# A change to a kernel

A Trainium2 kernel in raw Bass. Each change is traced through the code before it is run; then its result is given, and at the end why.

## The inputs

The reference program's inputs, by name, type and shape:

~~~text
x: float32 [3125, 256]
src: int32 [50000]
dst: int32 [50000]
edge_attr_64: float32 [50000, 64]
L0_gnn_W1: float32 [256, 256]
L0_gnn_b1: float32 [256]
L0_gnn_W2: float32 [256, 256]
L0_gnn_b2: float32 [256]
L0_gnn_W3: float32 [256, 256]
L0_gnn_b3: float32 [256]
L1_gnn_Wv: float32 [256, 256]
L1_gnn_bv: float32 [256]
L1_gnn_wq: float32 [256]
L1_gnn_bq: float32 []
L1_gnn_wk: float32 [256]
L1_gnn_bk: float32 []
L2_gnn_eps: float32 []
L2_gnn_ee_w1: float32 [64, 256]
L2_gnn_ee_b1: float32 [256]
L2_gnn_ee_w2: float32 [256, 256]
L2_gnn_ee_b2: float32 [256]
L2_gnn_w1: float32 [256, 1024]
L2_gnn_b1: float32 [1024]
L2_gnn_g1: float32 [1024]
L2_gnn_be1: float32 [1024]
L2_gnn_w2: float32 [1024, 1024]
L2_gnn_b2: float32 [1024]
L2_gnn_g2: float32 [1024]
L2_gnn_be2: float32 [1024]
L2_gnn_w3: float32 [1024, 256]
L2_gnn_b3: float32 [256]
L2_gnn_bn_g: float32 [256]
L2_gnn_bn_b: float32 [256]
L3_gnn_W1: float32 [256, 256]
L3_gnn_a1_src: float32 [256]
L3_gnn_a1_dst: float32 [256]
L3_gnn_b1: float32 [256]
L3_gnn_W2: float32 [256, 256]
L3_gnn_a2_src: float32 [256]
L3_gnn_a2_dst: float32 [256]
L3_gnn_b2: float32 [256]
~~~

## The kernel

This version passes the check below. Parts that the changes do not touch are left out, as marked.

~~~python
import numpy as np
from contextlib import ExitStack
import concourse.bass as bass
from concourse import mybir
F32 = mybir.dt.float32
F16 = mybir.dt.float16
BF16 = mybir.dt.bfloat16
I32 = mybir.dt.int32
ALU = mybir.AluOpType
ACT = mybir.ActivationFunctionType
AX = mybir.AxisListType
N, D, E, EDIM, HID = 3125, 256, 50000, 64, 1024
P = 125
NB = N // P
NPAIR = E // (2 * P)
PAD = 128
LO = 2048.0
BIG = 1e30
LN_EPS = 1e-5
SLOPE = 0.2
GB = 5
NG = NB // GB
CENTER = 1562
# ... lines 24 to 26 left out
def sb_of(nc, ctx):
    return lambda name, shape, dt: ctx.enter_context(nc.sbuf_tensor(name, shape, dt))
def sem_of(nc, ctx):
    def sem(name):
        TAKEN.append(nc.alloc_semaphore(name))
        return TAKEN[-1]
    return sem
# ... lines 34 to 37 left out
def row_bcast(vec, parts, n):
    return bass.AP(vec.tensor, vec.offset, [[0, parts], [1, n]])
def stage_windows(nc, k, dst):
    with ExitStack() as ctx:
        sb, sem = sb_of(nc, ctx), sem_of(nc, ctx)
        H = NPAIR // 2
# ... lines 44 to 55 left out
        s_in, s_tab, s_diag, s_row, s_win, s_out = (sem(x) for x in (
            "w_in", "w_tables", "w_diag", "w_rows", "w_windows", "w_out"))
        rows = k.ps[0:NB, 0, 0:4 * H].rearrange("p (s h) -> p s h", s=4)
        with nc.Block() as block:
            @block.sync
            def _(sp):
# ... lines 62 to 65 left out
                sp.dma_start(k.windows[:], k.windows_dram.rearrange("b s -> (b s)")[None, :]).then_inc(s_out, 16)
                sp.wait_ge(s_out, 32)
            @block.gpsimd
            def _(pool):
                pool.memset(k.src_iota[:], 9999.0)
                pool.drain()
                pool.iota(k.src_iota[:, :, 0:P], pattern=[[P, NB], [1, P]], base=-CENTER, channel_multiplier=0,
                          allow_small_or_imprecise_dtypes=True)
                pool.iota(k.dst_iota[:], pattern=[[1, P]], base=0, channel_multiplier=0,
# ... lines 75 to 87 left out
            def _(dve):
# ... lines 89 to 97 left out
                for s in range(4):
                    dve.tensor_scalar(diag[:, s, :], k.ident[0:H, 0:H], ext[:, s:s + 1], None, ALU.mult)
# ... lines 100 to 103 left out
                dve.scalar_tensor_tensor(meets[:], rows[:, 0:2, :], blk_hi[:, 0:1], meets[:], ALU.is_lt, ALU.mult)
                dve.drain()
                dve.scalar_tensor_tensor(cand[:, 0], pair_id[:], float(NPAIR + 1), meets[:], ALU.subtract, ALU.mult)
                dve.tensor_tensor(cand[:, 1], pair_id[:], meets[:], ALU.mult)
                dve.drain()
                dve.tensor_reduce(lohi[:, 0:1], cand[:, 0], AX.XY, ALU.min)
                dve.tensor_reduce(lohi[:, 1:2], cand[:, 1], AX.XY, ALU.max)
                dve.drain()
                dve.tensor_scalar(lohi[:, 0:1], lohi[:, 0:1], float(NPAIR), float(NPAIR - 1), ALU.add, ALU.min)
                dve.drain()
                dve.scalar_tensor_tensor(lohi[:, 1:2], lohi[:, 0:1], 1.0, lohi[:, 1:2], ALU.add, ALU.max)
                dve.drain()
                dve.tensor_copy(lohi_i[:], lohi[:])
                dve.drain().then_inc(s_win, 1)
            @block.tensor
            def _(pe):
                pe.wait_ge(s_diag, 1)
                for s in range(4):
                    mm = pe.matmul(rows[:, s, :], ones[:, :], diag[:, s, :], start=(s == 0), stop=True,
# ... lines 123 to 244 stand in the diff
                    lo, hi = window(pe, b)
                    pe.wait_ge(s_evac, b * 2 + 2)
                    for bank in range(7):
                        pe.matmul(k.ps[:, bank, :], zero[:, 0:128], zero[:], start=True, stop=True,
# ... lines 249 to 267 stand in the diff
    for i in range(GB):
        step(i, i)
    with eng.Fori(1, NG) as it:
        for i in range(GB):
            step(it * GB + i, i)
    for i in range(tail):
        step(NB + i, i)
def at(s, lag, first=0):
    return not isinstance(s, int) or first <= s - lag < NB
def slot(s, lag, i):
    return (i - lag) % GB
BANK3 = (0, 1, 0, 1, 2)
def split(dve, hi, lo, x2048):
    dve.tensor_scalar(hi, x2048, 1.0 / LO, None, ALU.mult)
    dve.drain()
    return dve.scalar_tensor_tensor(lo, hi, -LO, x2048, ALU.mult, ALU.add)
def stage_first_split(nc, k, x, parts):
    with ExitStack() as ctx:
        sb, sem = sb_of(nc, ctx), sem_of(nc, ctx)
        g = sb("first_g", [P, 2, D], F32)
        s_x, s_deg, s_root = sem("f_x"), sem("f_deg"), sem("f_root")
        with nc.Block() as block:
# ... lines 290 to 297 left out
            def _(dve):
                dve.tensor_scalar(k.deg1[:], k.deg[:], 1.0, None, ALU.add).then_inc(s_deg, 1)
# ... lines 300 to 302 left out
                dve.tensor_scalar(k.dinv_lo[:], k.dinv[:], LO, None, ALU.mult)
                dve.wait_ge(s_x, 16)
                dve.drain()
                with dve.Fori(0, NB) as b:
                    dve.tensor_scalar(g[:, 0, :], k.xs[:, bass.ds(b, 1), :].rearrange("p a d -> p (a d)"),
                                      k.dinv_lo[:, bass.ds(b, 1)], None, ALU.mult)
                    dve.drain()
                    out = parts[:, bass.ds(b, 1), :].rearrange("p a d -> p (a d)")
                    split(dve, out[:, 0:D], out[:, D:2 * D], g[:, 0, :])
                    dve.drain()
def blk(t, b):
    if isinstance(b, int):
        return t[:, b, :]
    return t[:, bass.ds(b, 1), :].rearrange("p a n -> p (a n)")
def col(t, b):
    return t[:, b:b + 1] if isinstance(b, int) else t[:, bass.ds(b, 1)]
def stage_aggregate(nc, k, name, parts, finish, w, bias, out_parts=None, rb1=None, eps=None):
    gin = finish == "gin"
    with ExitStack() as ctx:
        sb0, sem0 = sb_of(nc, ctx), sem_of(nc, ctx)
        sb = lambda n, s, d: sb0(f"{name}_{n}", s, d)
        sem = lambda n: sem0(f"{name}_{n}")
        a_ring = sb("a_ring", [128, GB, N], F16)
        wt = sb("w", [128, 2, D], F32)
        brow = sb("bias", [P, D], F32)
        z_lo = sb("z_lo", [P, GB, D], F32)
        z = sb("z", [P, GB, D], F32)
        zt = sb("zt", [128, GB, 2, P], F32)
        t = sb("t", [P, D], F32)
        g = sb("g", [P, D], F32)
        s_a = [sem(f"a{i}") for i in range(GB)]
        s_w, s_agg, s_zlo, s_z, s_tr, s_zt, s_y, s_post = (sem(x) for x in (
            "w", "agg", "zlo", "z", "tr", "zt", "y", "post"))
        ps_t = k.ps[:, 6, 0:2 * P].rearrange("p (h n) -> p h n", h=2)
# ... lines 337 to 343 stand in the diff
            s_e = [sem(f"e{i}") for i in range(GB)]
            s_er = sem("er")
            nw = 4
        with nc.Block() as block:
            @block.sync
            def _(sp):
                sp.dma_start(wt[:], w.rearrange("(h p) n -> p h n", h=2)).then_inc(s_w, 16)
                sp.dma_start(brow[:], row_bcast(bias, P, D)).then_inc(s_w, 16)
                if gin:
                    sp.dma_start(rb1row[:], row_bcast(rb1, P, D)).then_inc(s_w, 16)
                    sp.dma_start(eps1[:], row_bcast(eps, P, 1)).then_inc(s_w, 16)
                for i in range(GB):
                    sp.dma_start(a_ring[:, i, :], k.a_dram[i]).then_inc(s_a[i], 16)
                    if gin:
                        sp.dma_start(e_in[:, i, :], k.e_dram[i]).then_inc(s_e[i], 16)
                with sp.Fori(1, NG) as it:
                    for i in range(GB):
                        b = it * GB + i
                        sp.wait_ge(s_agg, it * GB + (i - GB + 1))
                        sp.dma_start(a_ring[:, i, :], k.a_dram[bass.ds(b, 1)].rearrange("a p n -> (a p) n")).then_inc(s_a[i], 16)
                        if gin:
                            sp.wait_ge(s_er, it * GB + (i - GB + 1))
                            sp.dma_start(e_in[:, i, :], k.e_dram[bass.ds(b, 1)].rearrange("a p n -> (a p) n")).then_inc(s_e[i], 16)
            @block.tensor
            def _(pe):
                pe.wait_ge(s_w, 16 * nw)
                def step(s, i, it=None):
# ... lines 371 to 378 left out
                    if at(s, 1):
                        j = slot(s, 1, i)
                        pe.wait_ge(s_z, s)
                        if not isinstance(s, int) or s >= 2:
                            pe.wait_ge(s_zt, s - 1)
                        src = er if gin else z
# ... lines 385 to 387 left out
                    if at(s, 2):
                        j = slot(s, 2, i)
                        pe.wait_ge(s_zt, s - 1)
                        if not isinstance(s, int) or s >= 3:
                            pe.wait_ge(s_post, s - 2)
                        for h in range(2):
                            mm = pe.matmul(ps_y, zt[:, j, h, :], wt[:, h, :], start=(h == 0), stop=(h == 1))
                        mm.then_inc(s_y, 1)
                for i in range(GB):
                    step(i, i)
                with pe.Fori(1, NG) as it:
# ... lines 399 to 403 left out
            def _(act):
                def step(s, i):
                    if at(s, 0):
                        act.wait_ge(s_agg, s + 1)
                        act.mul(z_lo[:, i, :], k.ps[0:P, BANK3[i], D:2 * D], 1.0 / LO).then_inc(s_zlo, 1)
                    if at(s, 1):
                        act.wait_ge(s_tr, s)
                        if not isinstance(s, int) or s >= GB + 1:
                            act.wait_ge(s_y, s - GB)
                        act.copy(zt[:, slot(s, 1, i)], ps_t).then_inc(s_zt, 1)
                in_steps(act, step, 1)
            @block.vector
            def _(dve):
                dve.wait_ge(s_w, 16 * nw)
                if gin:
                    dve.tensor_scalar(rb1row[:], rb1row[:], 0.0, None, ALU.max)
                    dve.tensor_scalar(eps1[:], eps1[:], 1.0, None, ALU.add)
                    dve.drain()
                def step(s, i, it=None):
# ... lines 423 to 429 stand in the diff
                    if at(s, 2):
                        b = s - 2
                        dve.wait_ge(s_y, s - 1)
                        if gin:
                            dve.scalar_tensor_tensor(t[:], blk(k.xs, b), eps1[:, 0:1], z[:, slot(s, 2, i), :],
                                                     ALU.mult, ALU.add)
                            dve.scalar_tensor_tensor(g[:], brow[:], col(k.deg1, b), ps_y, ALU.mult,
                                                     ALU.add).then_inc(s_post, 1)
                            dve.drain()
                            dve.tensor_tensor(blk(k.y, b), t[:], g[:], ALU.add)
                            dve.drain()
                            return
                        dve.scalar_tensor_tensor(t[:], ps_y, col(k.dinv, b), brow[:], ALU.mult,
                                                 ALU.add).then_inc(s_post, 1)
                        dve.drain()
                        if finish == "gcn":
                            dve.tensor_scalar(g[:], t[:], 0.0, col(k.dinv_lo, b), ALU.max, ALU.mult)
# ... lines 447 to 449 left out
                        else:
                            dve.tensor_tensor(blk(k.xs, b), t[:], blk(k.xs, b), ALU.add)
# ... lines 452 to 456 left out
                with dve.Fori(1, NG) as it:
# ... lines 458 to 461 left out
def stage_project(nc, k, name, source, norm, w=None, bias=None, wq=None, wk=None, bq=None, bk=None, parts=None):
    project = w is not None
    with ExitStack() as ctx:
        sb0, sem0 = sb_of(nc, ctx), sem_of(nc, ctx)
        sb = lambda n, s, d: sb0(f"{name}_{n}", s, d)
        sem = lambda n: sem0(f"{name}_{n}")
# ... lines 468 to 475 left out
        s_w, s_x, s_tr, s_xt, s_y, s_h, s_var, s_root = (sem(x) for x in (
# ... lines 477 to 482 left out
        with nc.Block() as block:
            @block.sync
            def _(sp):
                if project:
                    sp.dma_start(wt[:], w.rearrange("(h p) n -> p h n", h=2)).then_inc(s_w, 16)
                    sp.dma_start(wqk[:, 0, :], row_bcast(wq, P, D)).then_inc(s_w, 16)
                    sp.dma_start(wqk[:, 1, :], row_bcast(wk, P, D)).then_inc(s_w, 16)
                    if bias is not None:
                        sp.dma_start(brow[:], row_bcast(bias, P, D)).then_inc(s_w, 16)
                    if bq is not None:
                        sp.dma_start(bqk[:, 0:1], row_bcast(bq, P, 1)).then_inc(s_w, 16)
                        sp.dma_start(bqk[:, 1:2], row_bcast(bk, P, 1)).then_inc(s_w, 16)
# ... lines 495 to 506 left out
            def _(pe):
                if not project:
                    return
                pe.wait_ge(s_w, 16 * loads)
                def step(s, i):
# ... lines 512 to 517 left out
                    if at(s, 1):
                        j = slot(s, 1, i)
                        pe.wait_ge(s_xt, s)
                        if not isinstance(s, int) or s >= 3:
                            pe.wait_ge(s_h, s - 2)
                        for h in range(2):
                            mm = pe.matmul(ps_y[BANK3[j]], xt[:, j, h, :], wt[:, h, :], start=(h == 0), stop=(h == 1))
                        mm.then_inc(s_y, 1)
                in_steps(pe, step, 1)
            @block.vector
            def _(dve):
                if norm:
# ... lines 530 to 532 left out
                    dve.tensor_scalar(k.rstd[:], k.mv[:, :, 1], LN_EPS, None, ALU.add).then_inc(s_var, 1)
# ... lines 534 to 537 left out
                if project:
                    dve.memset(k.h[:, :, D:D + 1], 1.0)
                    dve.wait_ge(s_w, 16 * loads)
                def step(s, i):
                    if at(s, 0):
                        if norm:
                            dve.tensor_scalar(blk(k.xs, s), blk(k.xs, s), col(k.mean, s), col(k.rstd, s),
                                              ALU.subtract, ALU.mult)
                            dve.drain()
                        if project:
                            if not isinstance(s, int) or s >= GB:
                                dve.wait_ge(s_tr, s - GB + 1)
                            dve.tensor_scalar(xin[:, i, :], blk(source, s), 1.0, None, ALU.mult).then_inc(s_x, 1)
                        if parts is not None:
                            dve.tensor_scalar(g[:], blk(k.xs, s), LO, None, ALU.mult)
# ... lines 553 to 556 left out
                    if project and at(s, 2):
# ... lines 558 to 561 left out
                        if bias is None:
                            dve.tensor_scalar(h, ps_y[BANK3[j]], 1.0, None, ALU.mult).then_inc(s_h, 1)
                        else:
                            dve.tensor_tensor(h, ps_y[BANK3[j]], brow[:], ALU.add).then_inc(s_h, 1)
                        dve.drain()
                        for v in range(2):
                            dve.tensor_tensor(prod[:, v, :], h, wqk[:, v, :], ALU.mult)
                        dve.drain()
                        dve.tensor_reduce(col(k.q, b), prod[:, 0, :], AX.X, ALU.add)
                        dve.tensor_reduce(col(k.kk, b), prod[:, 1, :], AX.X, ALU.add)
                        dve.drain()
                in_steps(dve, step, 2 if project else 0)
                if bq is not None:
                    dve.tensor_scalar(k.q[:], k.q[:], bqk[:, 0:1], None, ALU.add)
                    dve.tensor_scalar(k.kk[:], k.kk[:], bqk[:, 1:2], None, ALU.add)
                    dve.drain()
                if project:
                    dve.tensor_scalar(k.q_slope[:], k.q[:], SLOPE, None, ALU.mult)
def stage_attention(nc, k, name, finish, bias=None):
# ... lines 581 to 583 left out
    with ExitStack() as ctx:
        sb0, sem0 = sb_of(nc, ctx), sem_of(nc, ctx)
        sb = lambda n, s, d: sb0(f"{name}_{n}", s, d)
        sem = lambda n: sem0(f"{name}_{n}")
        counts = sb("counts", [128, NG, GB, GB * P], F16)
        masks = sb("masks", [128, NG, GB, GB * P], BF16)
# ... lines 590 to 603 left out
        s_cnt = [sem(f"cnt{n}") for n in range(NG)]
        s_mask = [sem(f"mask{n}") for n in range(NG)]
        s_w, s_max, s_qmax, s_tr, s_diag, s_bc, s_r, s_e, s_x, s_p, s_pv, s_out, s_set = (sem(v) for v in (
# ... lines 607 to 610 left out
        def piece(dram, g, n):
            src = dram[g * GB:(g + 1) * GB] if isinstance(g, int) else dram[bass.ds(g * GB, GB)]
            return src.rearrange("b p n -> p b n")[:, :, n * GB * P:(n + 1) * GB * P]
        def chunk(tile, c):
            return tile[0:P, c // GB, :, (c % GB) * P:(c % GB + 1) * P]
# ... lines 616 to 626 left out
        with nc.Block() as block:
            @block.sync
            def _(sp):
                if bias is not None:
                    sp.dma_start(brow[:], row_bcast(bias, P, D)).then_inc(s_w, 16)
                for n in range(NG):
                    sp.dma_start(masks[:, n], piece(k.m_dram, 0, n)).then_inc(s_mask[n], 16)
                for n in range(NG):
                    sp.dma_start(counts[:, n], piece(k.a_dram, 0, n)).then_inc(s_cnt[n], 16)
                for n in range(NG):
                    sp.wait_ge(s_max, GB * (n + 1))
                    sp.dma_start(masks[:, n], piece(k.m_dram, 1, n)).then_inc(s_mask[n], 16)
                def body(g, last_mask):
                    for n in range(NG):
                        if not last_mask:
                            sp.wait_ge(s_max, g * NB + (NB + GB * (n + 1)))
                            sp.dma_start(masks[:, n], piece(k.m_dram, g + 2, n)).then_inc(s_mask[n], 16)
                        sp.wait_ge(s_p, g * NB + GB * (n + 1))
                        sp.dma_start(counts[:, n], piece(k.a_dram, g + 1, n)).then_inc(s_cnt[n], 16)
# ... lines 646 to 649 left out
            def _(act):
                act.preload_act_table(ACT.Exp)
                def body(g, first, last):
                    act.wait_ge(s_bc, g + 1)
                    if not first:
                        act.wait_ge(s_e, g * NB)
                    for r in range(2):
                        many, one = spread(r)
                        act.copy(rrow[:, r, 0:4, :], many)
                        act.copy(rrow[:, r, 4, :], one)
                    act.drain().then_inc(s_r, 1)
                    for c in range(NB):
                        if not (first and c < E_SLOTS):
                            act.wait_ge(s_x, g * NB + (c - E_SLOTS + 1))
                        m = e_slot(c)
                        act.activation(e[:, m, 0, :], rrow[:, 0].rearrange("p j n -> p (j n)"), ACT.Exp,
                                       bias=k.q[:, c:c + 1])
                        act.activation(e[:, m, 1, :], rrow[:, 1].rearrange("p j n -> p (j n)"), ACT.Exp,
                                       bias=k.q_slope[:, c:c + 1]).then_inc(s_e, 1)
                groups(act, body)
            @block.vector
            def _(dve):
                dve.memset(ones[:], 1.0)
                dve.tensor_scalar(kslope[:], k.kk[:], SLOPE, None, ALU.mult)
                if bias is not None:
                    dve.wait_ge(s_w, 16)
                dve.drain().then_inc(s_set, 1)
                def greatest(g, c):
                    if c % GB == 0:
                        dve.wait_ge(s_mask[c // GB], g * 16 + 16)
                    if c == 0:
                        dve.tensor_scalar(qmax[:], chunk(masks, c), k.q[:, c:c + 1], None, ALU.add).then_inc(s_max, 1)
# ... lines 682 to 706 left out
                def take(g):
# ... lines 708 to 712 left out
                    for j in range(GB):
                        other = blk(k.xs, g * GB + j) if finish == "res" else brow[:]
                        dve.scalar_tensor_tensor(t[:, j, :], k.ps[0:P, j, 0:D], den[:, j:j + 1], other, ALU.mult,
                                                 ALU.add).then_inc(s_out, 1)
# ... lines 717 to 730 left out
                def body(g, first, last):
                    for c in range(NB):
                        dve.wait_ge(s_e, g * NB + (c + 1))
                        m = e_slot(c)
                        if not (first and c == 0):
                            dve.wait_ge(s_p, g * NB + c)
                        dve.tensor_tensor(x[:].rearrange("p j n -> p (j n)"), e[:, m, 0, :], e[:, m, 1, :],
                                          ALU.max).then_inc(s_x, 1)
                        if not last:
                            for n in maxima(c):
                                greatest(g + 1, n)
                        if c % GB == 0:
                            dve.wait_ge(s_cnt[c // GB], g * 16 + 16)
                        if not (first and c < P_SLOTS):
                            dve.wait_ge(s_pv, g * NB + (c - P_SLOTS + 1))
                        dve.wait_ge(s_x, g * NB + (c + 1))
                        dve.scalar_tensor_tensor(p[:, p_slot(c)], x[:], 1.0, chunk(counts, c), ALU.min,
                                                 ALU.mult).then_inc(s_p, 1)
                        if c == 0 and not first:
                            take(g - 1)
                        if 2 <= c < 2 + GB and not first:
                            settle(g - 1, c - 2)
                        if c == AHEAD - 1 and not last:
                            dve.drain().then_inc(s_qmax, 1)
                        if c == AHEAD + 1 and not last:
                            limits(g + 1)
# ... lines 757 to 765 left out
            def _(pe):
                pe.wait_ge(s_set, 1)
# ... lines 768 to 775 left out
                def rows(g):
                    pe.wait_ge(s_diag, g + 1)
                    for r in range(2):
                        many, one = spread(r)
                        pe.matmul(many, ones[:], diag[:, r, 0:4, :], start=True, stop=True, skip_group_check=True)
                        mm = pe.matmul(one, ones[:], diag[:, r, 4, :], start=True, stop=True, skip_group_check=True)
                    mm.then_inc(s_bc, 1)
                def body(g, first, last):
                    for c in range(NB):
                        pe.wait_ge(s_p, g * NB + (c + 1))
                        for j in range(GB):
                            if c == 0 and not first:
                                pe.wait_ge(s_out, (g - 1) * GB + (j + 1))
                            mm = pe.matmul(k.ps[0:P, j, 0:D + 1], p[:, p_slot(c), j, :], k.h[:, c, :],
                                           start=(c == 0), stop=(c == NB - 1))
                        mm.then_inc(s_pv, 1)
                        if c == AHEAD and not last:
                            turn(g + 1)
                        if c == AHEAD + 2 and not last:
                            rows(g + 1)
# ... lines 796 to 798 left out
def stage_mlp(nc, k, w):
    KH = HID // 128
    with ExitStack() as ctx:
        sb, sem = sb_of(nc, ctx), sem_of(nc, ctx)
# ... lines 803 to 818 left out
        s_w, s_in, s_tr0, s_ht = sem("m_w"), sem("m_in"), sem("m_tr0"), sem("m_ht")
        s_mm = [sem("m_mm1"), sem("m_mm2"), sem("m_mm3")]
        s_var = [sem("m_var1"), sem("m_var2"), sem("m_var3")]
        s_root = [sem("m_root1"), sem("m_root2"), sem("m_root3")]
        s_scale = [sem("m_scale1"), sem("m_scale2")]
        s_un = [sem("m_un1"), sem("m_un2")]
        s_tr = [sem("m_tr1"), sem("m_tr2")]
        s_ut = [sem("m_ut1"), sem("m_ut2")]
        s_read = [sem("m_read1"), sem("m_read2"), sem("m_read3")]
# ... lines 828 to 831 left out
        with nc.Block() as block:
            @block.sync
            def _(sp):
                sp.dma_start(w1[:], w["w1"].rearrange("(c p) n -> p c n", p=128)).then_inc(s_w, 16)
                sp.dma_start(w2[:], w["w2"].rearrange("(c p) n -> p c n", p=128)).then_inc(s_w, 16)
                sp.dma_start(w3[:], w["w3"].rearrange("(c p) n -> p c n", p=128)).then_inc(s_w, 16)
                for n, v in enumerate(("b1", "b2")):
                    sp.dma_start(rows[:, n, :], row_bcast(w[v], P, HID)).then_inc(s_w, 16)
                for n, v in enumerate(("b3", "bn_g", "bn_b")):
                    sp.dma_start(rows3[:, n, :], row_bcast(w[v], P, D)).then_inc(s_w, 16)
                for n, v in enumerate(("g1", "be1", "g2", "be2")):
                    with nc.allow_non_contiguous_dma(reason="4 vectors of 1024"):
                        sp.dma_start(cols[:, n, :], w[v].rearrange("(c p) -> p c", p=128)).then_inc(s_w, 16)
# ... lines 845 to 851 left out
            def _(pe):
                pe.wait_ge(s_w, 16 * 12)
# ... lines 854 to 858 left out
                def first(b, begin=False):
# ... lines 860 to 862 left out
                    for n in range(2):
                        for c in range(2):
                            mm = pe.matmul(ps_m[0][:, n, :], ht[:, c, :], w1[:, c, n * 512:(n + 1) * 512],
                                           start=(c == 0), stop=(c == 1))
                    mm.then_inc(s_mm[0], 1)
# ... lines 868 to 873 left out
                def second(b, n, bring_in=False):
                    for c in range(KH):
# ... lines 876 to 879 left out
                        mm = pe.matmul(ps_m[1][:, n, :], ut[:, 0, c, :], w2[:, c, n * 512:(n + 1) * 512],
                                       start=(c == 0), stop=(c == KH - 1))
                    mm.then_inc(s_mm[1], 1)
                def third(b):
                    for c in range(KH):
                        pe.wait_ge(s_ut[1], b * KH + (c + 1))
                        mm = pe.matmul(ps_3, ut[:, 1, c, :], w3[:, c, :], start=(c == 0), stop=(c == KH - 1))
                    mm.then_inc(s_mm[2], 1)
                def before():
                    turn_input(0)
                    first(0, begin=True)
                def part(b, begin, end):
                    if not isinstance(b, int) or b >= 2:
# ... lines 893 to 897 left out
                    if not end:
                        first(b + 1)
                    if not begin:
                        pe.wait_ge(s_ut[0], b * KH + KH)
                        turn(1, b - 1)
                        if not isinstance(b, int) or b >= 2:
# ... lines 904 to 911 left out
            def _(act):
                act.preload_act_table(ACT.Sqrt)
                act.wait_ge(s_w, 16 * 12)
# ... lines 915 to 920 left out
                def hidden(l, b):
                    root(l, b)
                    act.wait_ge(s_scale[l], b + 1)
                    act.activation(un[:, l, :], u[:, l, :], ACT.Identity, bias=rs[:, l, 1:2],
                                   scale=rs[:, l, 0:1]).then_inc(s_un[l], 1)
                def turned(l, b):
                    for c in range(KH):
                        if c % 4 == 0:
                            act.wait_ge(s_tr[l], b * 2 + (c // 4 + 1))
                        act.activation(ut[:, l, c, :], ps_u[:, c // 4, c % 4, :], ACT.Relu,
                                       bias=cols[:, 2 * l + 1, c:c + 1],
                                       scale=cols[:, 2 * l, c:c + 1]).then_inc(s_ut[l], 1)
# ... lines 933 to 935 left out
                def part(b, begin, end):
# ... lines 937 to 941 left out
                    if not begin:
                        if not isinstance(b, int) or b >= 2:
# ... lines 944 to 955 left out
            def _(dve):
                dve.wait_ge(s_w, 16 * 12)
                def scales(l, b):
                    dve.bn_aggr(mv[:, l, :], st[:, l] if l < 2 else st3[:])
                    dve.drain()
                    dve.tensor_scalar(rs[:, l, 0:1], mv[:, l, 1:2], LN_EPS, None, ALU.add).then_inc(s_var[l], 1)
# ... lines 962 to 964 left out
                def hidden(l, b, begin=False):
# ... lines 966 to 968 left out
                    dve.tensor_tensor(u[:, l, :].rearrange("p (m n) -> p m n", m=2), ps_m[l],
                                      rows[:, l, :].rearrange("p (m n) -> p m n", m=2), ALU.add).then_inc(s_read[l], 1)
# ... lines 971 to 975 left out
                    dve.scalar_tensor_tensor(rs[:, l, 1:2], mv[:, l, 0:1], -1.0, rs[:, l, 0:1], ALU.mult,
                                             ALU.mult).then_inc(s_scale[l], 1)
                def bring(b, begin=False):
                    if not begin:
                        dve.wait_ge(s_tr0, b)
                    dve.tensor_scalar(hin[:], blk(k.y, b), 1.0, None, ALU.mult).then_inc(s_in, 1)
                def out(b):
                    dve.wait_ge(s_mm[2], b + 1)
                    dve.tensor_tensor(r3[:], ps_3, rows3[:, 0, :], ALU.add).then_inc(s_read[2], 1)
                    dve.drain()
                    dve.tensor_tensor(r3[:], r3[:], blk(k.xs, b), ALU.add)
# ... lines 987 to 990 left out
                    dve.tensor_scalar(r3[:], r3[:], mv[:, 2, 0:1], rs[:, 2, 0:1], ALU.subtract, ALU.mult)
                    dve.drain()
                    dve.tensor_tensor(r3[:], r3[:], rows3[:, 1, :], ALU.mult)
                    dve.drain()
                    dve.tensor_tensor(r3[:], r3[:], rows3[:, 2, :], ALU.add)
                    dve.drain()
                    dve.scalar_tensor_tensor(blk(k.xs, b), r3[:], 0.0, blk(k.xs, b), ALU.max, ALU.add)
# ... lines 998 to 1012 left out
def stage_add_loops(nc, k):
    with ExitStack() as ctx:
        sb, sem = sb_of(nc, ctx), sem_of(nc, ctx)
        diag = sb("loops", [P, NB, P], F16)
        open_ = sb("loops_open", [P, NB, P], BF16)
        s_in, s_add, s_out = sem("l_in"), sem("l_add"), sem("l_out")
        with nc.Block() as block:
            @block.sync
            def _(sp):
                for b in range(NB):
                    sp.dma_start(diag[:, b, :], k.a_dram[b, 0:P, b * P:(b + 1) * P]).then_inc(s_in, 16)
                    sp.dma_start(open_[:, b, :], k.m_dram[b, 0:P, b * P:(b + 1) * P]).then_inc(s_in, 16)
                sp.wait_ge(s_add, 1)
                for b in range(NB):
                    sp.dma_start(k.a_dram[b, 0:P, b * P:(b + 1) * P], diag[:, b, :]).then_inc(s_out, 16)
                    sp.dma_start(k.m_dram[b, 0:P, b * P:(b + 1) * P], open_[:, b, :]).then_inc(s_out, 16)
                sp.wait_ge(s_out, 32 * NB)
            @block.vector
            def _(dve):
                dve.wait_ge(s_in, 32 * NB)
                each = k.ident16[:].unsqueeze(1).to_broadcast([P, NB, P])
                dve.tensor_tensor(diag[:], diag[:], each, ALU.add)
                dve.scalar_tensor_tensor(open_[:], each, 0.0, open_[:], ALU.is_equal, ALU.mult)
                dve.drain().then_inc(s_add, 1)
def stage_last(nc, k, out):
    with ExitStack() as ctx:
        sem = sem_of(nc, ctx)
        s_norm, s_store = sem("o_norm"), sem("o_store")
        with nc.Block() as block:
            @block.sync
            def _(sp):
                sp.dma_start(out.rearrange("(b p) d -> p b d", p=P), k.xs[:]).then_inc(s_store, 16)
                sp.wait_ge(s_store, 16)
def program(nc, ins, outs, upto=99):
    TAKEN.clear()
    with ExitStack() as ctx:
        sb = sb_of(nc, ctx)
        k = Core()
        k.ps = ctx.enter_context(nc.psum_tensor("ps", [128, 8, 512], F32))
        k.ident = sb("ident", [128, 128], F32)
        k.ident16 = sb("ident16", [P, P], F16)
        k.windows = sb("windows", [1, 2 * NB], I32)
        k.deg, k.deg1, k.dinv, k.dinv_lo, k.rstd, k.mean, k.q, k.kk, k.q_slope = (sb(v, [P, NB], F32) for v in (
            "deg", "deg1", "dinv", "dinv_lo", "rstd", "mean", "q", "kk", "q_slope"))
        k.stats = sb("stats", [P, NB, 6], F32)
        k.mv = sb("mv", [P, NB, 2], F32)
# ... lines 1059 to 1065 stand in the diff
            k.dst_iota = sbe("dst_iota", [128, P], F32)
            stage_windows(nc, k, ins["dst"])
            stage_edges(nc, k, ins["srcT"], ins["dstT"], ins["eaT"], ins["L2_gnn_ee_w1"], ins["L2_gnn_ee_b1"])
        k.xs = sb("xs", [P, NB, D], F32)
        def finish():
            stage_last(nc, k, outs["out"])
        with ExitStack() as gcn:
            sbg = sb_of(nc, gcn)
            pa, pb = sbg("parts_a", [P, NB, 2 * D], F16), sbg("parts_b", [P, NB, 2 * D], F16)
            stage_first_split(nc, k, ins["x"], pa)
            stage_aggregate(nc, k, "g1", pa, "gcn", ins["W1T"], ins["L0_gnn_b1"], out_parts=pb)
            stage_aggregate(nc, k, "g2", pb, "gcn", ins["W2T"], ins["L0_gnn_b2"], out_parts=pa)
            stage_aggregate(nc, k, "g3", pa, "last", ins["W3T"], ins["L0_gnn_b3"])
        if upto == 1:
            return finish()
        with ExitStack() as att:
            k.h = sb_of(nc, att)("h_att", [P, NB, D + 1], F32)
# ... lines 1083 to 1088 left out
        with ExitStack() as gin:
            pa = sb_of(nc, gin)("parts_c", [P, NB, 2 * D], F16)
# ... lines 1091 to 1100 left out
        stage_attention(nc, k, "t3", "relu", ins["L3_gnn_b1"])
# ... lines 1102 to 1110 left out
def kernel(**inputs):
# ... lines 1112 to 1116 left out
    a["eaT"] = np.ascontiguousarray(inputs["edge_attr_64"].T)
# ... lines 1118 to 1120 left out
    ins = {n: nc.dram_tensor("in_" + n, v.shape, mybir.dt.from_np(v.dtype), kind="ExternalInput").ap()
           for n, v in a.items()}
    out = nc.dram_tensor("out_x", (N, D), F32, kind="ExternalOutput").ap()
# ... lines 1124 to 1126 left out
~~~

## The check

Each version is built for the chip and then run in the instruction-level simulator with its race detector on. The run must end, and the outputs must be finite and agree with the reference within bounds. A version can fail by a data race, a semaphore race, a deadlock, NaN or inf, wrong values, a read of memory that it has not written, or a refusal by the build. The simulator fills memory that was never written with NaN and refuses most reads of bytes that still belong to an earlier tile.

## Change 1, to the kernel above

~~~diff
--- before.py
+++ after.py
@@ -123,122 +123,185 @@
                                    skip_group_check=True)
                 mm.then_inc(s_row, 1)
 def stage_edges(nc, k, srcT, dstT, eaT, ee_w1, ee_b1):
+    SCALE = 16.0
+    B_HI, B_LO = EDIM, 96
     with ExitStack() as ctx:
         sb, sem = sb_of(nc, ctx), sem_of(nc, ctx)
         ids_i = sb("ids_i", [P, 2, 2 * NPAIR], I32)
         src_f = sb("src_f", [P, 2 * NPAIR], F32)
         dst_f = sb("dst_f", [P, 2 * NPAIR], F32)
-        dst_blk = sb("dst_blk", [P, P], F32)
+        dst_blk = sb("dst_blk", [P, P], F16)
         src_hot = sb("src_hot", [P, 2, NB, PAD], F16)
         dst_hot = sb("dst_hot", [P, 2, P], F16)
-        dst_hot32 = sb("dst_hot32", [P, 2, P], F32)
-        ea = sb("ea", [EDIM + 1, 2, P], F32)
-        w_edge = sb("w_edge", [EDIM + 1, D], F32)
-        relu = sb("relu_e", [P, 2, D + 1], F32)
+        ea = sb("ea", [128, 2, P], F32)
+        f_hilo = sb("f_hilo", [128, 2, P], F16)
+        f_low = sb("f_low", [B_LO + 1, 2, P], F16)
+        w_in = sb("w_in_e", [128, 2, D], F32)
+        w_hi = sb("w_hi_e", [128, D], F16)
+        w_low = sb("w_low_e", [128, D], F16)
+        r_hi = sb("r_hi", [P, 2, D + 1], F16)
+        r_lo = sb("r_lo", [P, 2, D], F16)
         zero = sb("zero_e", [P, 512], F16)
         a_out = sb("a_out", [128, N], F16)
         m_out = sb("m_out", [128, N], BF16)
-        e_out = sb("e_out", [P, D + 1], F32)
-        s_ids, s_w, s_set, s_store = sem("e_ids"), sem("e_w"), sem("e_set"), sem("e_store")
-        s_ea = [sem("e_ea0"), sem("e_ea1")]
-        s_mlp, s_relu, s_acc = sem("e_mlp"), sem("e_relu"), sem("e_acc")
-        s_hot, s_evac, s_free, s_masks = sem("e_hot"), sem("e_evac"), sem("e_free"), sem("e_masks")
+        e_out = sb("e_out", [P, D], F32)
+        s_ids, s_w, s_set, s_store, s_mstore = (sem(x) for x in ("e_ids", "e_w", "e_set", "e_store", "e_mstore"))
+        s_ea, s_fhi, s_flo, s_mlp, s_rhi, s_rlo, s_hot, s_acc, s_evac, s_free, s_masks, s_mfree = (sem(x) for x in (
+            "e_ea", "e_fhi", "e_flo", "e_mlp", "e_rhi", "e_rlo", "e_hot", "e_acc", "e_evac", "e_free", "e_masks",
+            "e_mfree"))
+        s_used = [sem("e_used0"), sem("e_used1")]
         mlp = k.ps[0:P, 7, :].rearrange("p (i f) -> p i f", i=2)
         esum = k.ps[0:P, 6, 128:128 + D + 1]
         def chunk(c):
             return k.ps[:, c // 4, (c % 4) * P:(c % 4 + 1) * P]
         def window(eng, b):
-            lo = eng.value_load(k.windows[0:1, bass.ds(b * 2, 1)], min_val=0, max_val=NPAIR - 1)
-            hi = eng.value_load(k.windows[0:1, bass.ds(b * 2 + 1, 1)], min_val=1, max_val=NPAIR)
+            at2 = b * 2
+            lo_at = k.windows[0:1, at2:at2 + 1] if isinstance(b, int) else k.windows[0:1, bass.ds(at2, 1)]
+            hi_at = k.windows[0:1, at2 + 1:at2 + 2] if isinstance(b, int) else k.windows[0:1, bass.ds(at2 + 1, 1)]
+            lo = eng.value_load(lo_at, min_val=0, max_val=NPAIR - 1)
+            hi = eng.value_load(hi_at, min_val=1, max_val=NPAIR)
             return lo, hi
+        def dram(t, b):
+            return t[b] if isinstance(b, int) else t[bass.ds(b, 1)].rearrange("a p n -> (a p) n")
         with nc.Block() as block:
             @block.sync
             def _(sp):
                 sp.dma_start(ids_i[:, 0], srcT).then_inc(s_ids, 16)
                 sp.dma_start(ids_i[:, 1], dstT).then_inc(s_ids, 16)
-                sp.dma_start(w_edge[0:EDIM], ee_w1).then_inc(s_w, 16)
-                sp.dma_start(w_edge[EDIM:EDIM + 1], ee_b1[None, :]).then_inc(s_w, 16)
+                for half in range(2):
+                    sp.dma_start(w_in[half * EDIM:(half + 1) * EDIM, 0, :], ee_w1).then_inc(s_w, 16)
+                sp.wait_ge(s_set, 1)
+                for row in (B_HI, B_LO):
+                    sp.dma_start(w_in[row:row + 1, 1, :], ee_b1[None, :]).then_inc(s_w, 16)
                 done = sp.alloc_register("sp_pairs")
                 sp.reg_mov(done, 0)
                 with sp.Fori(0, NB) as b:
                     lo, hi = window(sp, b)
                     with sp.Fori(lo, hi) as j:
                         t = sp.snap(done)
-                        for i in range(2):
-                            sp.wait_ge(s_mlp, t * 2 + (i + 1))
-                            sp.dma_start(ea[0:EDIM, i, :], eaT[:, bass.ds((j * 2 + i) * P, P)]).then_inc(s_ea[i], 16)
+                        sp.wait_ge(s_flo, t + 1)
+                        sp.wait_ge(s_fhi, t * 2 + 2)
+                        for half in range(2):
+                            sp.dma_start(ea[half * EDIM:(half + 1) * EDIM].rearrange("p i e -> p (i e)"),
+                                         eaT[:, bass.ds(j * (2 * P), 2 * P)]).then_inc(s_ea, 16)
                         sp.reg_add(done, done, 1)
             @block.gpsimd
             def _(pool):
                 with pool.Fori(0, NB) as b:
+                    pool.wait_ge(s_evac, b * 2 + 4)
+                    pool.drain()
+                    pool.dma_start(dram(k.a_dram, b), a_out[:]).then_inc(s_store, 16)
+                    pool.dma_start(dram(k.e_dram, b), e_out[:]).then_inc(s_store, 16)
+                    pool.wait_ge(s_store, b * 32 + 32)
+                    pool.sem_inc(s_free, 1)
                     pool.wait_ge(s_masks, b + 1)
-                    pool.dma_start(k.a_dram[bass.ds(b, 1)].rearrange("a p n -> (a p) n"), a_out[:]).then_inc(s_store, 16)
-                    pool.dma_start(k.m_dram[bass.ds(b, 1)].rearrange("a p n -> (a p) n"), m_out[:]).then_inc(s_store, 16)
-                    pool.dma_start(k.e_dram[bass.ds(b, 1)].rearrange("a p n -> (a p) n"), e_out[:]).then_inc(s_store, 16)
-                    pool.wait_ge(s_store, b * 48 + 48)
-                    pool.sem_inc(s_free, 1)
+                    pool.drain()
+                    pool.dma_start(dram(k.m_dram, b), m_out[:]).then_inc(s_mstore, 16)
+                    pool.wait_ge(s_mstore, b * 16 + 16)
+                    pool.sem_inc(s_mfree, 1)
             @block.vector
             def _(dve):
+                dve.memset(w_in[EDIM:128, 1, :], 0.0)
+                dve.drain().then_inc(s_set, 1)
                 dve.memset(zero[:], 0.0)
-                dve.memset(relu[:, :, D:D + 1], 1.0)
-                dve.memset(ea[EDIM:EDIM + 1], 1.0)
-                dve.tensor_copy(dst_blk[:], k.dst_iota[0:P])
+                dve.memset(r_hi[:, :, D:D + 1], 1.0)
+                dve.memset(f_low[B_HI:B_LO], 1.0)
+                dve.memset(f_low[B_LO:B_LO + 1], 1.0 / LO)
+                dve.tensor_scalar(dst_blk[:], k.dst_iota[0:P], float(-CENTER), None, ALU.add)
                 dve.wait_ge(s_ids, 32)
                 dve.tensor_scalar(src_f[:], ids_i[:, 0], float(-CENTER), None, ALU.add)
-                dve.tensor_copy(dst_f[:], ids_i[:, 1])
+                dve.tensor_scalar(dst_f[:], ids_i[:, 1], float(-CENTER), None, ALU.add)
+                dve.wait_ge(s_w, 64)
+                dve.tensor_copy(w_hi[:], w_in[:, 0, :])
+                dve.tensor_scalar(w_in[EDIM:128, 1, :], w_in[EDIM:128, 1, :], SCALE, None, ALU.mult)
+                dve.drain()
+                dve.tensor_tensor(w_in[0:EDIM, 0, :], w_in[0:EDIM, 0, :], w_hi[0:EDIM], ALU.subtract)
+                dve.tensor_copy(w_low[EDIM:128], w_in[EDIM:128, 1, :])
+                dve.drain()
+                dve.tensor_scalar(w_low[0:EDIM], w_in[0:EDIM, 0, :], LO, None, ALU.mult)
+                dve.tensor_tensor(w_in[B_LO:B_LO + 1, 1, :], w_in[B_LO:B_LO + 1, 1, :], w_low[B_LO:B_LO + 1], ALU.subtract)
+                dve.drain()
+                dve.tensor_scalar(w_low[B_LO:B_LO + 1], w_in[B_LO:B_LO + 1, 1, :], LO, None, ALU.mult)
                 dve.drain().then_inc(s_set, 1)
-                dve.sem_inc(s_free, 1)
                 done = dve.alloc_register("dve_pairs")
                 dve.reg_mov(done, 0)
-                with dve.Fori(0, NB) as b:
+                def masks(b):
+                    dve.wait_ge(s_evac, b * 2 + 4)
+                    dve.wait_ge(s_mfree, b + 1)
+                    dve.tensor_scalar(m_out[:], a_out[:], 0.0, -BIG, ALU.is_equal, ALU.mult)
+                    dve.drain().then_inc(s_masks, 1)
+                def body(b, first=False):
                     lo, hi = window(dve, b)
                     with dve.Fori(lo, hi) as j:
                         t = dve.snap(done)
+                        dve.wait_ge(s_fhi, t * 2 + 4)
+                        dve.scalar_tensor_tensor(f_hilo[EDIM:128], ea[EDIM:128], SCALE, f_hilo[EDIM:128], ALU.mult,
+                                                 ALU.subtract).then_inc(s_flo, 1)
                         for i in range(2):
                             dve.wait_ge(s_acc, t * 2 + (i + 1))
                             dve.tensor_scalar(dst_hot[:, i, :], dst_blk[:], dst_f[:, bass.ds(j * 2 + i, 1)], None, ALU.is_equal)
-                            dve.tensor_scalar(dst_hot32[:, i, :], dst_blk[:], dst_f[:, bass.ds(j * 2 + i, 1)], None, ALU.is_equal)
+                            dve.wait_ge(s_used[i], t + 1)
                             dve.tensor_scalar(src_hot[:, i], k.src_iota[0:P], src_f[:, bass.ds(j * 2 + i, 1)], None,
                                               ALU.is_equal).then_inc(s_hot, 1)
+                        dve.wait_ge(s_rhi, t + 1)
+                        dve.scalar_tensor_tensor(r_lo[:], mlp[:], 0.0, r_hi[:, :, 0:D], ALU.max,
+                                                 ALU.subtract).then_inc(s_rlo, 1)
                         dve.reg_add(done, done, 1)
                     dve.tensor_scalar(dst_blk[:], dst_blk[:], float(P), None, ALU.add)
+                    if not first:
+                        masks(b - 1)
                     dve.wait_ge(s_free, b + 1)
                     t = dve.snap(done)
                     dve.wait_ge(s_acc, t * 2 + 2)
                     dve.tensor_copy(a_out[:, 16 * P:24 * P].rearrange("p (k n) -> p k n", k=2), k.ps[:, 4:6, 0:4 * P])
                     dve.tensor_copy(a_out[:, 24 * P:], chunk(24))
-                    dve.tensor_copy(k.deg[:, bass.ds(b, 1)], esum[:, D:D + 1])
-                    dve.tensor_copy(e_out[:], esum)
+                    dve.tensor_copy(col(k.deg, b), esum[:, D:D + 1])
+                    dve.tensor_scalar(e_out[:], esum[:, 0:D], 1.0 / SCALE, None, ALU.mult)
                     dve.drain().then_inc(s_evac, 1)
-                    dve.wait_ge(s_evac, b * 2 + 4)
-                    dve.tensor_scalar(m_out[:], a_out[:], 0.0, -BIG, ALU.is_equal, ALU.mult).then_inc(s_masks, 1)
+                body(0, first=True)
+                with dve.Fori(1, NB) as b:
+                    body(b)
+                masks(NB - 1)
             @block.scalar
             def _(act):
                 act.preload_act_table(ACT.Relu)
-                act.wait_ge(s_set, 1)
-                act.sem_inc(s_relu, 1)
+                act.wait_ge(s_set, 2)
                 done = act.alloc_register("act_pairs")
                 act.reg_mov(done, 0)
-                with act.Fori(0, NB) as b:
+                def body(b, first=False):
                     lo, hi = window(act, b)
                     with act.Fori(lo, hi) as j:
                         t = act.snap(done)
+                        act.wait_ge(s_ea, t * 32 + 32)
+                        act.wait_ge(s_mlp, t * 2 + 2)
+                        act.activation(f_hilo[:], ea[:], ACT.Copy, scale=SCALE).then_inc(s_fhi, 1)
+                        act.activation(f_low[0:EDIM], ea[0:EDIM], ACT.Copy, scale=SCALE / LO).then_inc(s_fhi, 1)
                         act.wait_ge(s_acc, t * 2 + 2)
                         act.wait_ge(s_mlp, t * 2 + 4)
-                        act.activation(relu[:, :, 0:D], mlp[:], ACT.Relu).then_inc(s_relu, 1)
+                        act.activation(r_hi[:, :, 0:D], mlp[:], ACT.Relu).then_inc(s_rhi, 1)
                         act.reg_add(done, done, 1)
+                    if not first:
+                        act.wait_ge(s_masks, b)
                     act.wait_ge(s_free, b + 1)
                     t = act.snap(done)
                     act.wait_ge(s_acc, t * 2 + 2)
                     act.copy(a_out[:, 0:16 * P].rearrange("p (k n) -> p k n", k=4), k.ps[:, 0:4, 0:4 * P])
                     act.drain().then_inc(s_evac, 1)
+                body(0, first=True)
+                with act.Fori(1, NB) as b:
+                    body(b)
             @block.tensor
             def _(pe):
                 pe.sem_inc(s_mlp, 2)
                 pe.sem_inc(s_acc, 2)
                 pe.sem_inc(s_evac, 2)
-                pe.wait_ge(s_set, 1)
-                pe.wait_ge(s_w, 32)
+                pe.sem_inc(s_flo, 1)
+                pe.sem_inc(s_fhi, 2)
+                pe.sem_inc(s_free, 1)
+                pe.sem_inc(s_mfree, 1)
+                pe.sem_inc(s_used[0], 1)
+                pe.sem_inc(s_used[1], 1)
+                pe.wait_ge(s_set, 2)
                 done = pe.alloc_register("pe_pairs")
                 pe.reg_mov(done, 0)
                 with pe.Fori(0, NB) as b:
@@ -249,19 +312,23 @@
                                   skip_group_check=True)
                     with pe.Fori(lo, hi) as j:
                         t = pe.snap(done)
-                        pe.wait_ge(s_relu, t + 1)
+                        pe.wait_ge(s_flo, t + 2)
                         for i in range(2):
-                            pe.wait_ge(s_ea[i], t * 16 + 16)
-                            pe.matmul(mlp[:, i], ea[:, i, :], w_edge[:], start=True, stop=True,
+                            pe.matmul(mlp[:, i], f_hilo[:, i, :], w_hi[:], start=True, stop=False,
+                                      skip_group_check=True)
+                            pe.matmul(mlp[:, i], f_low[:, i, :], w_low[0:B_LO + 1], start=False, stop=True,
                                       skip_group_check=True).then_inc(s_mlp, 1)
                         for i in range(2):
                             pe.wait_ge(s_hot, t * 2 + (i + 1))
                             for c in range(NB):
-                                pe.matmul(chunk(c), src_hot[:, i, c, :], dst_hot[:, i, :], start=False, stop=False,
-                                          skip_group_check=True)
-                            if i == 0:
-                                pe.wait_ge(s_relu, t + 2)
-                            pe.matmul(esum, dst_hot32[:, i, :], relu[:, i, :], start=False, stop=False,
+                                mm = pe.matmul(chunk(c), src_hot[:, i, c, :], dst_hot[:, i, :], start=False, stop=False,
+                                               skip_group_check=True)
+                            mm.then_inc(s_used[i], 1)
+                        pe.wait_ge(s_rlo, t + 1)
+                        for i in range(2):
+                            pe.matmul(esum, dst_hot[:, i, :], r_hi[:, i, :], start=False, stop=False,
+                                      skip_group_check=True)
+                            pe.matmul(esum[:, 0:D], dst_hot[:, i, :], r_lo[:, i, :], start=False, stop=False,
                                       skip_group_check=True).then_inc(s_acc, 1)
                         pe.reg_add(done, done, 1)
 def in_steps(eng, step, tail):
@@ -337,7 +404,7 @@
         ps_y = k.ps[0:P, 7, 0:D]
         nw = 2
         if gin:
-            e_in = sb("e_in", [P, GB, D + 1], F32)
+            e_in = sb("e_in", [P, GB, D], F32)
             er = sb("er", [P, GB, D], F32)
             rb1row = sb("rb1", [P, D], F32)
             eps1 = sb("eps1", [P, 1], F32)
@@ -423,7 +490,7 @@
                     if at(s, 0):
                         if gin:
                             dve.wait_ge(s_e[i], 16 if it is None else it * 16 + 16)
-                            dve.tensor_tensor(er[:, i, :], e_in[:, i, 0:D], rb1row[:], ALU.add).then_inc(s_er, 1)
+                            dve.tensor_tensor(er[:, i, :], e_in[:, i, :], rb1row[:], ALU.add).then_inc(s_er, 1)
                         dve.wait_ge(s_zlo, s + 1)
                         dve.tensor_tensor(z[:, i, :], k.ps[0:P, BANK3[i], 0:D], z_lo[:, i, :],
                                           ALU.add).then_inc(s_z, 1)
@@ -1059,7 +1126,7 @@
         k.windows_dram = nc.dram_tensor("windows_dram", (NB, 2), I32).ap()
         k.a_dram = nc.dram_tensor("a_dram", (NB, 128, N), F16).ap()
         k.m_dram = nc.dram_tensor("m_dram", (NB, 128, N), BF16).ap()
-        k.e_dram = nc.dram_tensor("e_dram", (NB, P, D + 1), F32).ap()
+        k.e_dram = nc.dram_tensor("e_dram", (NB, P, D), F32).ap()
         with ExitStack() as early:
             sbe = sb_of(nc, early)
             k.src_iota = sbe("src_iota", [128, NB, PAD], F16)
~~~

### Trace

1. Hunks in order.
   - `stage_edges` buffers: `dst_blk` becomes F16. `dst_hot32`, `w_edge` and `relu` go. `ea` gets 128 rows, and `f_hilo`, `f_low`, `w_in`, `w_hi`, `w_low`, `r_hi`, `r_lo` are new. `e_out` drops a column.
   - Semaphores: `s_fhi`, `s_flo`, `s_rhi`, `s_rlo`, `s_mfree`, `s_mstore`, `s_used` are new, and `s_ea` is now one semaphore.
   - Sync: duplicate weight and bias loads, and two loads of `ea` per pair.
   - Pool: the A and E stores are split from the M store.
   - Vector: the preparation is longer, `masks(b - 1)` is deferred, and block 0 is peeled.
   - Scalar: two Copy activations precede the relu.
   - Tensor: two matmuls per `mlp` half (bank 7), and `esum` (bank 6) from two fp16 parts.
   - `e_in`, `er` and `e_dram` use width D.

2. Are the weights ready and arranged correctly? `memset(w_in[EDIM:128, 1, :], 0.0)` drains and raises `s_set` to 1. Only then does sync load the bias into rows 64 and 96. Four loads give `s_w` = 64, and vector waits for 64. `w_hi` copies slot 0, where both halves were loaded. The bias slot is scaled by 16, then a drain. `w_low[64:128]` takes it: row 64 = fp16(16b), row 96 the same, other rows 0. After another drain, `w_in` row 96 minus `w_low` row 96 is formed. After one more drain it is multiplied by 2048 into `w_low` row 96. Every dependent vector pair has a drain between. Rows 0:64 become (w - w_hi)*2048. All of `w_low[0:97]` is written.

3. Does the product come out? `f_hilo` rows 0:64 are fp16(16x). Rows 64:128 become 16x minus that, against the same `w_hi`. `f_low` rows 0:64 are 16x/2048 against `w_low`, rows 64:96 are 1.0 and row 96 is 1/2048. The sum is 16(xw + b), minus only a low-by-low term. Relu keeps the factor, and `e_out` divides by 16. Column D of `r_hi` stays 1.0 and feeds `deg` unscaled, and `r_lo` adds only to columns 0:D. The factors are exact powers of two.

4. Are the ids exact in fp16? `dst_blk` starts at -1562..-1438 and gains 125 per block. At b=24 it is 1438..1562, and the last unused addition gives at most 1687. All are integers below 2048, and `dst_f` has the same offset. The match holds.

5. Pair t=0. PE sets `s_mlp`=2, `s_acc`=2, `s_flo`=1, `s_fhi`=2. Sync needs `s_flo`>=1 and `s_fhi`>=2 and issues two loads, so `s_ea` reaches 32. ACT needs 32 and `s_mlp`>=2, then makes `s_fhi` 3 and 4. Vector needs 4, rewrites `f_hilo[64:128]` and sets `s_flo`=2. PE needs `s_flo`>=2, and its `mlp` pieces make `s_mlp` 4. ACT passes `t * 2 + 4` and sets `s_rhi`=1. Vector, after the hots, sets `s_rlo`=1. PE then accumulates `esum`, and `s_acc` becomes 4. Nothing loops back.

6. Can t=1 overwrite t=0's operands? Sync needs `s_flo`>=2 and `s_fhi`>=4, so both readers of `ea` are finished. ACT needs `s_mlp`>=4 before `f_hilo` and `f_low`, which is after PE's reads. `r_hi` needs `s_acc`>=4. `r_lo` follows vector's wait for `s_acc`>=4 at i=1. `dst_hot[i]` waits `t * 2 + (i + 1)`, so 3 and 4, which follow the matching `esum` matmuls. `src_hot[i]` waits `s_used[i]`>=2, after the 25th chunk. A middle t=100 has the same offsets: 3232, 202, 204, 102.

7. Does sharing `s_ea` between two loads allow an early pass? The only wait is at `t * 32 + 32`, the sum of both, and the next pair is not issued until ACT has passed it. The total is therefore full completion. `s_w` at 64 likewise covers all four loads.

8. Bank 7: the second half's `start=True` clears bits across the bank, as the Trainium skill's PSUM page states. The first half's two-matmul group is already closed by then, and its data stay. The readers are ACT after both halves, then vector after `s_rhi`. Next-pair writes follow `s_rlo` in PE's own stream. Vector and ACT therefore never meet PE, or each other, in bank 7.

9. Bank 6 holds chunk 24 and `esum`. The zero matmuls set the bits, and all later ones use `start=False`. Evacuation waits `s_acc` at `t * 2 + 2`, incremented by the last `esum` matmul, and PE completes matmuls in order. ACT reads banks 0 to 3, vector 4 to 6. PE zeroes again only at `s_evac`>=`b * 2 + 2`.

10. Block 0: `s_free`=1, and both evacuations raise `s_evac` from 2 to 4. Pool stores A and E, waits 32 and sets `s_free`=2, then waits `s_masks`>=1. PE starts block 1 on `s_evac`>=4. Does vector reach `masks(0)`? Its pair loop needs nothing from pool, so yes: `s_evac`>=4, `s_mfree`>=1, `s_masks`=1. It then needs `s_free`>=2, which pool gives before waiting on masks. ACT waits `s_masks`>=1 and `s_free`>=2, so its `a_out` write follows both the mask read and the store. Vector's own `a_out` write follows the mask's drain.

11. Block 12: `masks(11)` needs `s_evac`>=26 and `s_mfree`>=12, i.e. 1 plus stores 0..10, so `m_out` of block 10 is out. Last: `masks(24)` runs after the loop with `s_evac`>=52 (2 + 50) and `s_mfree`>=25. Pool then stores it and waits `s_mstore`>=400. The DRAM tensors are complete before the stage ends.

12. Can foreign increments satisfy an initial wait? Pool's first `s_free` needs `s_evac`=4, which needs waits that PE's increment served. ACT's `s_fhi` increments follow the load that waited on PE's 2. Vector's first `s_flo` follows `s_fhi`=4. Pool's first `s_mfree` follows `masks(0)`. ACT cannot raise `s_evac` twice before vector does, since `s_masks` and `s_free` lie between.

13. Operand rules. Partition starts are 0, 64 (64 or 32 rows) and 96 (1 row), and the two SBUF inputs of each vector instruction start together. `r_lo` has one PSUM input and an SBUF output. K is 128, then 97, with matching fp16 sides. N is 256 or 257, within a bank. The `ea` load is 64 by 250 on both sides. Growth in SBUF is small. The in-place `f_hilo` update uses identical patterns. `col` and `window` handle both an int and a register index, and `b - 1` starts at 0.

14. Width D: `e_out`, `e_dram`, `e_in` and the full-slice addition into `er` agree. No printed line reads the dropped column; degrees come from `k.deg`.

15. Nothing found stands as a fault. The riskiest new access is ACT's write of `a_out` while the deferred mask may still read it, closed by `act.wait_ge(s_masks, b)`. The next is the reuse of `f_hilo`, closed by `act.wait_ge(s_mlp, t * 2 + 2)`. A builder restriction on the peeled int forms remains a small unknown. The forecast is a pass.

Verdict before the run: it passes the check (chance of passing: 84 in 100).

### Result

The version passed the check.

## Why change 1 passed

A near version failed with a data race:

~~~text
PsumBankConflict: PSUM bank conflict (core 0): Activation READ(ps) and the earlier PE WRITE(ps) both use PSUM bank 7, partitions 0-31, and nothing orders them: the earlier instruction is PE instruction #15 and engine Activation is only synchronized with PE instructions through #13.
Prior Instruction I-684 :  PE Matmult out=[dt.float32@ps_set+3840:[[4096, 125], [1, 256]]] in=[dt.float16@w_low_e_set:[[256, 97], [1, 256]], dt.float16@f_low_set+125:[[250, 97], [1, 125]]] start_tensor_calc=False stop_tensor_calc=True tile_size=(128, 128) tile_position=(0, 0)  update:S[e_mlp]++1
[cut]
~~~

From that version to this one (the hunks that bear on the fault; 2 others are left out):

~~~diff
--- before.py
+++ after.py
@@ -242,8 +244,7 @@
                             dve.tensor_scalar(src_hot[:, i], k.src_iota[0:P], src_f[:, bass.ds(j * 2 + i, 1)], None,
                                               ALU.is_equal).then_inc(s_hot, 1)
-                        for i in range(2):
-                            dve.wait_ge(s_rhi, t * 2 + (i + 1))
-                            dve.scalar_tensor_tensor(r_lo[:, i, :], mlp[:, i], 0.0, r_hi[:, i, 0:D], ALU.max,
-                                                     ALU.subtract).then_inc(s_rlo, 1)
+                        dve.wait_ge(s_rhi, t + 1)
+                        dve.scalar_tensor_tensor(r_lo[:], mlp[:], 0.0, r_hi[:, :, 0:D], ALU.max,
+                                                 ALU.subtract).then_inc(s_rlo, 1)
                         dve.reg_add(done, done, 1)
                     dve.tensor_scalar(dst_blk[:], dst_blk[:], float(P), None, ALU.add)
@@ -277,7 +278,6 @@
                         act.activation(f_low[0:EDIM], ea[0:EDIM], ACT.Copy, scale=SCALE / LO).then_inc(s_fhi, 1)
                         act.wait_ge(s_acc, t * 2 + 2)
-                        for i in range(2):
-                            act.wait_ge(s_mlp, t * 2 + (i + 3))
-                            act.activation(r_hi[:, i, 0:D], mlp[:, i], ACT.Relu).then_inc(s_rhi, 1)
+                        act.wait_ge(s_mlp, t * 2 + 4)
+                        act.activation(r_hi[:, :, 0:D], mlp[:], ACT.Relu).then_inc(s_rhi, 1)
                         act.reg_add(done, done, 1)
                     if not first:
@@ -325,6 +325,6 @@
                                                skip_group_check=True)
                             mm.then_inc(s_used[i], 1)
+                        pe.wait_ge(s_rlo, t + 1)
                         for i in range(2):
-                            pe.wait_ge(s_rlo, t * 2 + (i + 1))
                             pe.matmul(esum, dst_hot[:, i, :], r_hi[:, i, :], start=False, stop=False,
                                       skip_group_check=True)
~~~

The easiest place to break was PSUM bank 7, where `mlp` keeps both halves of a pair. In the near version ACT waited `t * 2 + (i + 3)` and read half 0 once the first half's matmuls were done. PE could still be writing half 1 in the same bank.

The message shows this. The PE write sits at offset 3840 = 7*512 + 256, the second half, and reads `f_low` and `w_low`. It is PE instruction #15, while Activation is synchronized only through #13, likely the first half's last matmul. The two halves use disjoint columns, but the skill's PSUM page forbids two engines in one bank and quadrant at the same time, whatever the columns.

This version has `act.wait_ge(s_mlp, t * 2 + 4)` before one activation over both halves. `dve.wait_ge(s_rhi, t + 1)` then holds the vector read until ACT's only read is complete. The near version's vector read of half 0 could likewise meet ACT's read of half 1; no message names that pair (not run). `pe.wait_ge(s_rlo, t + 1)` keeps PE's next `mlp` writes behind the vector read.

On a chip. No chip run of this version is shown, and a pass in the simulator leaves that open.

The trace in hindsight. The forecast was right. Step 8 decided it: ACT reads "after both halves, then vector after `s_rhi`", with the next writes behind `s_rlo`. Step 5 had the count: `s_mlp` goes 2 to 4 and ACT needs 4 at t=0. Step 15 ranked the `a_out` reuse as riskiest; the near version points to bank 7, which step 8 had already closed. Step 13 called SBUF growth small without a sum; the printed buffers give 1790 bytes per partition. The pass settles the builder doubt about the peeled int forms. No step rested on left-out lines.

To carry over. When a change lets an engine read part of a PSUM bank early, check that its wait covers the other engines' last access to the whole bank and quadrant, not just the columns read; do the same between two reading engines.
